# A change to a kernel

A Trainium2 kernel in raw Bass. Each change is traced through the code before it is run; then its result is given, and at the end why.

## The inputs

From the reference program:

~~~python
kernel_name = 'mk_conv_preact_d1_conv_nchw192_834165'
_drawn_inputs = setup_inputs
def setup_inputs(seed: int = 0):
    np.random.seed(seed)
    _w = jnp.asarray
    def _rec_inputs():
        import jax
        import jax.numpy as jnp
        _gk = jax.random.key(seed)
        x = -0.000357 + 1 * jax.random.normal(jax.random.fold_in(_gk, 1), (32, 192, 56, 56), jnp.float32)
        return x
    x = _rec_inputs()
    def _L0_conv_setup():
        import jax, jax.numpy as jnp
        import numpy as np
        B, CIN, H, W = (32, 192, 56, 56)
        COUT, K, PAD, STRIDE = (192, 3, 1, 1)
        key = jax.random.key(seed)
        k1, k2 = jax.random.split(key, 2)
        x = jax.random.normal(k1, (B, CIN, H, W), dtype=jnp.float32)
        weight = jax.random.normal(k2, (COUT, CIN * K * K), dtype=jnp.float32) * 0.02
        bias = jnp.zeros((COUT,), dtype=jnp.float32)
        return {'x': x, 'weight': weight, 'bias': bias}
    _L0_conv_all = _L0_conv_setup()
    _L0_conv_in = {k: v for k, v in _L0_conv_all.items() if k in ('weight', 'bias', )}
    del _L0_conv_all
    return {
        "x": x,
        "L0_conv_weight": _L0_conv_in["weight"],
        "L0_conv_bias": _L0_conv_in["bias"],
    }
def setup_inputs(seed=0):
    import zlib
    import numpy as np
    out = dict(_drawn_inputs(seed))
    spreads = {'L0_conv_bias': (0.0, 0.1)}
    factors = {}
    for name, (base, spread) in spreads.items():
        noise = np.random.default_rng([zlib.crc32(name.encode()), seed]).standard_normal(out[name].shape)
        drawn = base * np.exp(spread * noise) if base else spread * noise
        out[name] = jnp.asarray(drawn.astype(out[name].dtype))
    for name, factor in factors.items():
        out[name] = (out[name] * factor).astype(out[name].dtype)
    return out
~~~

## The kernel

This version passes the check below. Parts that the changes do not touch are left out, as marked.

~~~python
from contextlib import ExitStack
import numpy as np
import concourse.bass as bass
from concourse import mybir
F32 = mybir.dt.float32
F16 = mybir.dt.float16
BF16 = mybir.dt.bfloat16
I32 = mybir.dt.int32
ALU = mybir.AluOpType
ACT = mybir.ActivationFunctionType
AX = mybir.AxisListType
P = 128
IMAGES, CH, H, W = 32, 192, 56, 56
REST = CH - P
GROUPS, EPS = 32, 1e-5
# ... lines 16 to 18 left out
PAIRS = IMAGES // 2
OUT = 4
POINTS = OUT + 2
TILES = (4, 3, 4, 3)
STEPS = len(TILES)
FIRST_ROW = [OUT * sum(TILES[:j]) for j in range(STEPS)]
MAXT = max(TILES)
WP = W + 2
assert OUT * sum(TILES) == H
SLOT = {1: 0, 3: 1, 2: 2, 4: 3, 0: 4, 5: 5}
STAGES, CHAINS = POINTS // 2, 2
A, B, R = 0, 1, 2
V_SCALE = 32.0
# ... lines 32 to 34 left out
FORWARD = {R: 0, A: 1, B: 2}
# ... lines 36 to 41 left out
def preact_conv(nc, x, w_rows, w_cols, bias, matrices, identity, out):
    with ExitStack() as ctx:
        def sb(name, shape, dt=F32):
            return ctx.enter_context(nc.sbuf_tensor(name, shape, dt))
        def sem(name):
            return ctx.enter_context(nc.semaphore(name))
        xt = sb("xt", [P, 2, 3, H + 2, W])
        diff = sb("diff", [P, MAXT, OUT, W])
        quad = sb("quad", [P, MAXT, 2, W])
        v = sb("v", [P, MAXT, POINTS, W])
        va = sb("va", [P, 2, 2, 2, MAXT, POINTS, WP], F16)
        vr = sb("vr", [P, 2, MAXT, POINTS, WP], F16)
# ... lines 54 to 60 stand in the diff
        us = sb("us", [P, POINTS, CH], F16)
        mats = sb("mats", [P, 4, P])
        ident = sb("ident", [P, P])
        ones = sb("ones", [P, P])
        zeros = sb("zeros", [P, W])
        biases = sb("biases", [P, 2])
        unscale = sb("unscale", [P, 2])
        scales = sb("scales", [P, 4, 2])
        diag = sb("diag", [P, 2, P])
        row_scale = sb("row_scale", [P, CH])
        unread = sb("unread", [P, H * W], BF16)
# ... lines 72 to 94 stand in the diff
        WIDE = TAPS * CH
        wr = [flat[:, i * WIDE:(i + 1) * WIDE] for i in (0, 1)]
        wc = [flat[:, i * WIDE:(i + 1) * WIDE].rearrange("p (i k o) -> p i k o", i=3, k=KX)
              for i in (2, 3)]
        PLANE = KX * CH
        u = [flat[:, at:at + 4 * PLANE].rearrange("p (s n) -> p s n", s=4) for at in (0, 4 * WIDE)]
        low_rest = st[:, 1].rearrange("p i a t s c -> p (i a t s c)")[:, 0:POINTS * PLANE]\
            .rearrange("p (s k o) -> p s k o", s=POINTS, k=KX)
        ps = ctx.enter_context(nc.psum_tensor("ps", [P, 8, 512], F32))
        STAT = 3 * CHAINS
        x_loaded = [[sem(f"x_loaded{p}{t}") for t in range(3)] for p in range(2)]
        rows_loaded = sem("rows_loaded")
        cols_loaded = [sem("cols_loaded0"), sem("cols_loaded1")]
        ident_loaded = sem("ident_loaded")
        const_loaded = sem("const_loaded")
        cleared = sem("cleared")
        set_dve = sem("set_dve")
        diag_ready = sem("diag_ready")
        spread_out = sem("spread_out")
        weights_summed = sem("weights_summed")
        planes_ready = sem("planes_ready")
# ... lines 116 to 135 stand in the diff
        stacked = [[sem(f"stacked{p}{i}") for i in (0, 1)] for p in (0, 1)]
        products = sem("products")
        copied = [sem(f"copied{t}") for t in range(3)]
        halved = sem("halved")
        rowed = [sem(f"rowed{t}") for t in range(3)]
        finished = [sem(f"finished{t}") for t in range(3)]
        y_stored = [[sem(f"y_stored{p}{t}") for t in range(3)] for p in range(2)]
# ... lines 143 to 149 stand in the diff
            g0, g2 = (wc[c][:, i].rearrange("p k o -> p (k o)") for i in (0, 2))
            for slots, planes, f in ((slice(0, 4, 2), u[c][:, 0:4:2], -1.0 / 6),
                                     (slice(1, 4, 2), u[c][:, 1:4:2], 1.0 / 24),
                                     (SLOT[0], g0, 0.25), (SLOT[5], g2, 0.125)):
                to = "p s k o -> p s (k o)" if isinstance(slots, slice) else "p k o -> p (k o)"
                yield high_[:, slots].rearrange(to), low_[:, slots].rearrange(to), planes, f
        block = ctx.enter_context(nc.Block())
        @block.sync
        def _(sp):
            def load(first, par, t):
                if t != R:
                    sp.dma_start(xt[:, par, t, 1:H + 1],
                                 x[bass.ds(first + t, 1), 0:P].rearrange("n c h w -> (n c) h w"))\
                      .then_inc(x_loaded[par][t], 16)
                else:
                    for i in (0, 1):
                        sp.dma_start(xt[i * REST:(i + 1) * REST, par, R, 1:H + 1],
                                     x[bass.ds(first + i, 1), P:CH].rearrange("n c h w -> (n c) h w"))\
                          .then_inc(x_loaded[par][R], 16)
            def store(first, par, t, j):
                rows = slice(FIRST_ROW[j], FIRST_ROW[j] + OUT * TILES[j])
                held = slice(rows.start + 1, rows.stop + 1)
                if t != R:
                    sp.dma_start(out[bass.ds(first + t, 1), 0:P, rows].rearrange("n c h w -> (n c) h w"),
                                 xt[:, par, t, held]).then_inc(y_stored[par][t], 16)
                else:
                    for i in (0, 1):
                        sp.dma_start(out[bass.ds(first + i, 1), P:CH, rows].rearrange("n c h w -> (n c) h w"),
                                     xt[i * REST:(i + 1) * REST, par, t, held]).then_inc(y_stored[par][t], 16)
            def stack(j, sp_):
                n = TILES[j] * POINTS * WP
                for i in (0, 1):
                    mine = slice(i * REST, (i + 1) * REST)
                    high = vr[mine, 0].rearrange("p t s c -> p (t s c)")
                    low = vr[mine, 1].rearrange("p t s c -> p (t s c)")
                    s1 = st[:, sp_, i, 0].rearrange("p t s c -> p (t s c)")
                    s2 = st[:, sp_, i, 1].rearrange("p t s c -> p (t s c)")
                    sp.dma_start(s1[0:REST, 0:n], high[:, 0:n]).then_inc(stacked[sp_][i], 16)
                    sp.dma_start(s1[REST:P, 0:n], low[:, 0:n]).then_inc(stacked[sp_][i], 16)
                    sp.dma_start(s2[0:REST, 0:n], high[:, 0:n]).then_inc(stacked[sp_][i], 16)
                    sp.dma_start(s2[REST:P, 0:n - 1], high[:, 1:n]).then_inc(stacked[sp_][i], 16)
            sp.dma_start(wr[0], w_rows[0:P]).then_inc(rows_loaded, 16)
            for i in (0, 1):
                sp.dma_start(wr[1][i * REST:(i + 1) * REST], w_rows[P:CH]).then_inc(rows_loaded, 16)
            sp.dma_start(ident[:], identity).then_inc(ident_loaded, 16)
            sp.dma_start(wc[0], w_cols[0:P]).then_inc(cols_loaded[0], 16)
            for t in (A, B, R):
                load(0, 0, t)
            for i in (0, 1):
                sp.dma_start(wc[1][i * REST:(i + 1) * REST], w_cols[P:CH]).then_inc(cols_loaded[1], 16)
            sp.dma_start(mats[:], matrices).then_inc(const_loaded, 16)
            sp.dma_start(biases[:, 0:1], bias[0:P]).then_inc(const_loaded, 16)
            for i in (0, 1):
                sp.dma_start(biases[i * REST:(i + 1) * REST, 1:2], bias[P:CH]).then_inc(const_loaded, 16)
            for par in (0, 1):
                for t in (A, B, R):
                    sp.sem_inc(y_stored[par][t], CREDIT)
            sp.wait_ge(low_ready[R], 1)
            stack(0, 0)
            sp.wait_ge(weights_ready, 1)
            def body(m, first=False, last=False):
                for par in (0, 1):
                    final = last and par == 1
                    image = 4 * m + 2 * par
                    for j in range(STEPS):
# ... lines 215 to 235 stand in the diff
                sp.wait_ge(finished[t], STEPS * PAIRS)
                store(IMAGES - 2, 1, t, STEPS - 1)
            for par in (0, 1):
                for t in (A, B, R):
                    sp.wait_ge(y_stored[par][t], STEPS * UNIT_INC[t] * (PAIRS // 2) + CREDIT)
        @block.tensor
        def _(pe):
            def average(rnd):
                src = (split_mean, split_spread)[rnd]
                for at, mats_ in ((slice(0, 2), (AA, RA)), (slice(2, 4), (AR, RR))):
# ... lines 246 to 248 left out
                mm.then_inc(moments_out, 1)
            def stage_of_products(stage, t, j):
# ... lines 251 to 253 left out
                for chain in range(CHAINS):
# ... lines 255 to 266 left out
                    for i_term, (lhs, tile_of, which, kx) in enumerate(terms):
                        for i in images:
                            at = slice(0, P) if t != R else slice(i * REST, (i + 1) * REST)
                            mm = nc.tensor.matmul(ps[at, CHAINS * t + chain, 0:n * W], lhs, tile_of(i, which, kx),
                                                  start=(stage == 0 and i_term == 0),
                                                  stop=(i_term == len(terms) - 1), skip_group_check=stage > 0)
                mm.then_inc(products, 1)
            pe.wait_ge(cleared, 1)
            pe.wait_ge(diag_ready, 1)
            nc.tensor.matmul(ps[:, 0, 0:P], ones[:], diag[:, 0], start=True, stop=True)
# ... lines 277 to 283 stand in the diff
            pe.wait_ge(weights_ready, 1)
            def body(n, last=False):
                for j in range(STEPS):
                    k = STEPS * n + j
                    for stage in range(STAGES):
                        for t in (A, B, R):
# ... lines 290 to 299 stand in the diff
                            stage_of_products(stage, t, j)
            for n in range(PAIRS):
                body(n, last=n == PAIRS - 1)
        @block.scalar
        def _(act):
            def sum_x(p, par, t, m, at):
                act.wait_ge(x_loaded[par][t], UNIT_INC[t] * (m + 1))
                act.wait_ge(summed, SUMS * p + at)
                nc.scalar.activation(unread[:], x_flat(par, t), ACT.Copy, accum_out=total[:, t:t + 1])\
# ... lines 309 to 321 stand in the diff
                n = TILES[j]
                act.wait_ge(v_ready, 3 * k + FORWARD[t] + 1)
                to = va[:, j % 2, t, 0, 0:n] if t != R else vr[:, 0, 0:n]
                nc.scalar.mul(to[:, :, :, 1:1 + W].rearrange("p t s c -> p (t s) c"),
                              v[:, 0:n].rearrange("p t s c -> p (t s) c"), rstd[:, par, t:t + 1])\
                  .then_inc(high_ready, 1)
            def copy_stage(stage, k, t, j):
                n, c = TILES[j] * W, t // 2
                act.wait_ge(products, STEP_PRODUCTS * k + 3 * stage + t + 1)
                if stage == 0:
                    act.wait_ge(halved, 3 * k + t + 1)
                else:
# ... lines 334 to 356 stand in the diff
            act.wait_ge(weights_ready, 1)
            def body(m, first=False, last=False):
                for par in (0, 1):
                    final = last and par == 1
                    p, p_par = 2 * m + par + 1, 1 - par
                    for j in range(STEPS):
# ... lines 363 to 456 stand in the diff
            def link(ins):
# ... lines 458 to 485 stand in the diff
                                               ALU.mult, ALU.add)
# ... lines 487 to 492 stand in the diff
                  .then_inc(v_ready, 1)
            def low(k, t, par, j):
                n = TILES[j]
                dve.wait_ge(high_ready, 3 * k + FORWARD[t] + 1)
                src = va[:, j % 2, t] if t != R else vr
                view = lambda part_: src[:, part_, 0:n, :, 1:1 + W].rearrange("p t s c -> p (t s) c")
                nc.vector.scalar_tensor_tensor(view(1), v[:, 0:n].rearrange("p t s c -> p (t s) c"),
                                               rstd[:, par, t:t + 1], view(0), ALU.mult, ALU.subtract)\
                  .then_inc(low_ready[t], 1)
            def halve(k, t, j):
                n = TILES[j] * W
                dve.wait_ge(copied[t], STAGES * k + 3)
                nc.vector.scalar_tensor_tensor(rest[:, t, :, 0:n], prod[:, t, 0, :, 0:n], 2.0, prod[:, t, 1, :, 0:n],
                                               ALU.mult, ALU.subtract).then_inc(halved, 1)
            def rows(k, t, j):
# ... lines 508 to 529 stand in the diff
            nc.vector.memset(zeros[:], 0.0).then_inc(cleared, 1)
# ... lines 531 to 540 stand in the diff
            dve.sem_inc(halved, 3)
            dve.wait_ge(weights_summed, 2)
            link(nc.vector.tensor_scalar(scales[:, 1], scales[:, 0], LEAST, None, ALU.max))
            link(nc.vector.tensor_scalar(scales[:, 2].bitcast(I32), scales[:, 1].bitcast(I32), EXPONENT, None,
                                         ALU.bitwise_and))
            link(nc.vector.tensor_scalar(unscale[:], scales[:, 2], 1.0 / (U_SCALE * V_SCALE), None, ALU.mult))
            link(nc.vector.reciprocal(scales[:, 3], unscale[:]))
            dve.wait_ge(ident_loaded, 16)
            for c in (0, 1):
                link(nc.vector.tensor_scalar(diag[:, c], ident[:], scales[:, 3, c:c + 1], 1.0 / V_SCALE,
                                             ALU.mult, ALU.mult))
            dve.sem_inc(diag_ready, 1)
            dve.wait_ge(spread_out, 1)
            link(nc.vector.tensor_copy(row_scale[:, 0:P], ps[:, 0, 0:P]))
            link(nc.vector.tensor_copy(row_scale[:, P:CH], ps[:, 1, 0:REST]))
            def scale_weights(c):
                dve.wait_ge(cols_loaded[c], 16 * (c + 1))
                g = wc[c].rearrange("p i k o -> p (i k) o")
                link(nc.vector.tensor_tensor(g, g, row_scale[:].unsqueeze(1).to_broadcast([P, TAPS, CH]), ALU.mult))
            def transform_weights(c):
                g0, g1, g2 = (wc[c][:, i].rearrange("p k o -> p (k o)") for i in range(3))
                to = {i: u[c][:, SLOT[i]] for i in range(1, 5)}
                nc.vector.tensor_tensor(to[1], g0, g2, ALU.add)
# ... lines 564 to 571 stand in the diff
                for n, (high_, low_, planes, f) in enumerate(u_parts(c)):
                    if c == 1:
# ... lines 574 to 581 stand in the diff
            for high_, _, planes, f in u_parts(0):
                ins = nc.vector.tensor_scalar(high_, planes, f, None, ALU.mult)
            link(ins)
            weights_low_parts(0)
            scale_weights(1)
            transform_weights(1)
            dve.sem_inc(planes_ready, 1)
            weights_low_parts(1)
            for i in (0, 1):
                mine = slice(i * REST, (i + 1) * REST)
                nc.vector.tensor_copy(us[mine], low_rest[mine, :, i])
            link(nc.vector.tensor_copy(ul[:], low_rest[:, :, KX - 1]))
            dve.sem_inc(weights_ready, 1)
# ... lines 595 to 605 stand in the diff
                    p = 2 * m + par + 1
# ... lines 607 to 653 stand in the diff
                rows(STEPS * PAIRS - 1, t, STEPS - 1)
                add_x(STEPS * PAIRS - 1, t, 1, STEPS - 1)
def kernel(x, L0_conv_weight, L0_conv_bias):
    import concourse.bacc as bacc
# ... lines 658 to 673 left out
~~~

## The check

Each version is built for the chip and then run in the instruction-level simulator with its race detector on. The run must end, and the outputs must be finite and agree with the reference within bounds. A version can fail by a data race, a semaphore race, a deadlock, NaN or inf, wrong values, a read of memory that it has not written, or a refusal by the build. The simulator fills memory that was never written with NaN and refuses most reads of bytes that still belong to an earlier tile.

## Change 1, to the kernel above

~~~diff
--- before.py
+++ after.py
@@ -54,7 +54,7 @@
         st = sb("st", [P, 2, 2, 2, MAXT, POINTS, WP], F16)
         prod = sb("prod", [P, 3, STAGES, CHAINS, MAXT * W])
         rest = sb("rest", [P, 3, CHAINS, MAXT * W])
-        part = sb("part", [P, MAXT, OUT, W])
+        part = sb("part", [P, 2, MAXT, OUT, W])
         ua = sb("ua", [P, 2, POINTS, KX, CH], F16)
         ur = sb("ur", [P, POINTS, KX, CH], F16)
         ul = sb("ul", [P, POINTS, CH], F16)
@@ -72,23 +72,16 @@
         total = sb("total", [P, 3])
         neg_mean = sb("neg_mean", [P, 3])
         squares = sb("squares", [P, 3])
-        spread = sb("spread", [P, 3])
         dev = sb("dev", [P, 3])
-        neg_group = sb("neg_group", [P, 3])
-        group_mask = sb("group_mask", [P, 4])
         split_mean = sb("split_mean", [P, 4])
         split_spread = sb("split_spread", [P, 4])
-        mean4 = sb("mean4", [P, 4])
-        picked = sb("picked", [P, 4])
-        rstd4 = sb("rstd4", [P, 4])
-        ve = sb("ve", [P, 4])
-        sd = sb("sd", [P, 4])
-        r0 = sb("r0", [P, 4])
-        r1 = sb("r1", [P, 4])
-        half = sb("half", [P, 4])
-        three = sb("three", [P, 4])
-        zero = sb("zero", [P, 2])
-        per_channel = sb("per_channel", [P, 3])
+        mean = sb("mean", [P, 3])
+        mean_side = sb("mean_side", [P, 3])
+        ve = sb("ve", [P, 3])
+        sd = sb("sd", [P, 3])
+        eps = sb("eps", [P, 1])
+        r0 = sb("r0", [P, 3])
+        r1 = sb("r1", [P, 3])
         rstd = sb("rstd", [P, 2, 3])
         mean6 = sb("mean6", [P, 2, 3])
         flat = xt[:, 1, :, :, :].rearrange("p u h w -> p (u h w)")
@@ -116,20 +109,16 @@
         weights_high = sem("weights_high")
         weights_ready = sem("weights_ready")
         summed = sem("summed")
-        means_split = sem("means_split")
         moments_out = sem("moments_out")
-        means_ready = sem("means_ready")
+        centred = sem("centred")
+        mean_ready = sem("mean_ready")
         spread_ready = sem("spread_ready")
         var_ready = sem("var_ready")
         sd_ready = sem("sd_ready")
-        inverse_ready = sem("inverse_ready")
-        stat_pool = sem("stat_pool")
-        pool_set = sem("pool_set")
+        stat_dve = sem("stat_dve")
         rstd_ready = sem("rstd_ready")
-        sp_passed = sem("sp_passed")
-        pool_passed = sem("pool_passed")
-        mean_ready = sem("mean_ready")
         diffed = sem("diffed")
+        quaded = sem("quaded")
         v_ready = sem("v_ready")
         high_ready = sem("high_ready")
         low_ready = [sem(f"low_ready{t}") for t in range(3)]
@@ -143,7 +132,7 @@
         STACK_INC = 4 * 16
         UNIT_INC = [16, 16, 32]
         STEP_PRODUCTS = 3 * STAGES
-        SUMS = 9
+        SUMS, CENTRED = 10, 7
         CREDIT = 16
         def u_parts(c):
             high_, low_ = (ua[:, 0], ua[:, 1]) if c == 0 else (ur[:], low_rest)
@@ -215,21 +204,20 @@
                         k = 8 * m + 4 * par + j
                         if not (final and j == STEPS - 1):
                             sp.wait_ge(low_ready[R], k + 2)
-                            sp.sem_inc(sp_passed, 1)
                             if not (first and (par, j) == (0, 0)):
                                 sp.wait_ge(products, STEP_PRODUCTS * k)
-                            sp.sem_inc(sp_passed, 1)
                             stack((j + 1) % STEPS, (j + 1) % 2)
-                        if not (first and (par, j) == (0, 0)):
-                            for t in (A, B, R):
-                                sp.wait_ge(finished[t], k)
-                                sp.sem_inc(sp_passed, 1)
-                                store(image - (2 if j == 0 else 0), par if j else 1 - par, t, (j - 1) % STEPS)
-                        if j == 0 and not final:
-                            for t in (A, B, R):
-                                sp.wait_ge(y_stored[1 - par][t], STEPS * UNIT_INC[t] * (m + par) + CREDIT)
-                                sp.sem_inc(sp_passed, 1)
-                                load(image + 2, 1 - par, t)
+                        def finish(*units):
+                            if not (first and (par, j) == (0, 0)):
+                                for t in units:
+                                    sp.wait_ge(finished[t], k)
+                                    store(image - (2 if j == 0 else 0), par if j else 1 - par, t, (j - 1) % STEPS)
+                            if j == 0 and not final:
+                                for t in units:
+                                    sp.wait_ge(y_stored[1 - par][t], STEPS * UNIT_INC[t] * (m + par) + CREDIT)
+                                    load(image + 2, 1 - par, t)
+                        finish(A, B)
+                        finish(R)
             for m in range(PAIRS // 2):
                 body(m, first=m == 0, last=m == PAIRS // 2 - 1)
             for t in (A, B, R):
@@ -277,7 +265,7 @@
             nc.tensor.matmul(ps[:, 1, 0:REST], ones[0:REST], diag[0:REST, 1, 0:REST], start=True, stop=True)\
               .then_inc(spread_out, 1)
             pe.wait_ge(const_loaded, 64)
-            pe.wait_ge(means_split, 1)
+            pe.wait_ge(summed, 7)
             average(0)
             pe.wait_ge(spread_ready, 1)
             average(1)
@@ -290,10 +278,10 @@
                             if stage == 0 and t != R:
                                 pe.wait_ge(low_ready[t], k + 1)
                                 pe.wait_ge(stacked[j % 2][t], STACK_INC * (2 * n + j // 2 + 1))
-                            if (j, stage, t) == (2, 0, A) and not last:
-                                pe.wait_ge(means_split, n + 2)
+                            if (j, stage, t) == (1, 2, B) and not last:
+                                pe.wait_ge(summed, SUMS * (n + 1) + 7)
                                 average(0)
-                            if (j, stage, t) == (2, 1, B) and not last:
+                            if (j, stage, t) == (2, 1, R) and not last:
                                 pe.wait_ge(spread_ready, n + 2)
                                 average(1)
                             pe.wait_ge(copied[t], STAGES * k + stage + 1)
@@ -309,13 +297,52 @@
                   .then_inc(summed, 1)
                 act.wait_ge(summed, SUMS * p + at + 1)
                 nc.scalar.mul(neg_mean[:, t:t + 1], total[:, t:t + 1], -1.0 / (H * W)).then_inc(summed, 1)
+            def split_means(p):
+                nc.scalar.mul(split_mean[:, 0:2], total[:, 0:2], -1.0 / (H * W))
+                for i in (0, 1):
+                    mine = slice(i * REST, (i + 1) * REST)
+                    ins = nc.scalar.mul(split_mean[mine, 2 + i:3 + i], total[mine, 2:3], -1.0 / (H * W))
+                ins.then_inc(summed, 1)
             def sum_squares(p, par, t, at):
                 act.wait_ge(summed, SUMS * p + at)
                 nc.scalar.activation(unread[:], x_flat(par, t), ACT.Square, bias=neg_mean[:, t:t + 1],
                                      accum_out=squares[:, t:t + 1]).then_inc(summed, 1)
+            def centre(p, par):
+                act.wait_ge(moments_out, 2 * p + 1)
+                nc.scalar.mul(mean[:, 0:2], ps[:, STAT, 0:2], -1.0).then_inc(centred, 1)
+                for i in (0, 1):
+                    mine = slice(i * REST, (i + 1) * REST)
+                    nc.scalar.mul(mean[mine, 2:3], ps[mine, STAT, 2 + i:3 + i], -1.0).then_inc(centred, 1)
+                act.wait_ge(centred, CENTRED * p + 3)
+                nc.scalar.mul(mean_side[:], mean[:], float(W)).then_inc(centred, 1)
+                nc.scalar.mul(mean6[:, par], mean[:], 6.0)
+                for t in (R, A, B):
+                    ins = nc.scalar.activation(xt[:, par, t, 0:H + 2:H + 1],
+                                               zeros[:].unsqueeze(1).to_broadcast([P, 2, W]),
+                                               ACT.Identity, bias=mean[:, t:t + 1])
+                ins.then_inc(mean_ready, 1)
+                act.wait_ge(centred, CENTRED * p + 4)
+                for t in (A, B, R):
+                    nc.scalar.activation(dev[:, t:t + 1], neg_mean[:, t:t + 1], ACT.Square,
+                                         bias=mean_side[:, t:t + 1], scale=float(W)).then_inc(centred, 1)
             def x_flat(par, t):
                 return xt[:, par, t, 1:H + 1].rearrange("p h w -> p (h w)")
+            def split_spreads(p):
+                act.wait_ge(summed, SUMS * p + 10)
+                act.wait_ge(centred, CENTRED * (p + 1))
+                for t, mine, at in ((A, slice(0, P), 0), (B, slice(0, P), 1),
+                                    (R, slice(0, REST), 2), (R, slice(REST, P), 3)):
+                    ins = nc.scalar.activation(split_spread[mine, at:at + 1], squares[mine, t:t + 1], ACT.Identity,
+                                               bias=dev[mine, t:t + 1])
+                ins.then_inc(spread_ready, 1)
             def deviation(p):
+                act.wait_ge(moments_out, 2 * p + 2)
+                for at, mine, col in ((slice(0, 2), slice(0, P), slice(0, 2)),
+                                      (slice(2, 3), slice(0, REST), slice(2, 3)),
+                                      (slice(2, 3), slice(REST, P), slice(3, 4))):
+                    ins = nc.scalar.activation(ve[mine, at], ps[mine, STAT + 1, col], ACT.Identity,
+                                               bias=eps[mine], scale=1.0 / (H * W))
+                ins.then_inc(var_ready, 1)
                 act.wait_ge(var_ready, p + 1)
                 nc.scalar.activation(sd[:], ve[:], ACT.Sqrt).then_inc(sd_ready, 1)
             def high(k, t, par, j):
@@ -334,23 +361,23 @@
                     act.wait_ge(rowed[t], k + 1)
                 nc.scalar.mul(prod[:, t, stage, :, 0:n], ps[:, CHAINS * t:CHAINS * (t + 1), 0:n], unscale[:, c:c + 1])\
                   .then_inc(copied[t], 1)
-            act.wait_ge(cleared, 1)
+            act.wait_ge(cleared, 7)
             nc.scalar.activation(sd[:, 0:1], ones[:, 0:1], ACT.Sqrt)
             act.wait_ge(rows_loaded, 48)
             for c in (0, 1):
                 nc.scalar.activation(wr[c], wr[c], ACT.Abs, accum_out=scales[:, 0, c:c + 1]).then_inc(weights_summed, 1)
             sum_x(0, 0, A, 0, 0)
             sum_x(0, 0, B, 0, 2)
-            sum_squares(0, 0, A, 4)
-            sum_x(0, 0, R, 0, 5)
-            sum_squares(0, 0, B, 7)
-            sum_squares(0, 0, R, 8)
+            sum_x(0, 0, R, 0, 4)
+            split_means(0)
+            for t in (A, B, R):
+                sum_squares(0, 0, t, 7 + t)
+            centre(0, 0)
+            split_spreads(0)
             act.wait_ge(planes_ready, 1)
             for high_, _, planes, f in u_parts(1):
                 nc.scalar.mul(high_, planes, f).then_inc(weights_high, 1)
             deviation(0)
-            act.wait_ge(cleared, 4)
-            act.wait_ge(const_loaded, 64)
             act.wait_ge(rstd_ready, 1)
             for t in (R, A, B):
                 high(0, t, 0, 0)
@@ -363,94 +390,46 @@
                         k = 8 * m + 4 * par + j
                         ahead = not (final and j == STEPS - 1)
                         jn, par_n = (j + 1) % STEPS, (par + (j + 1) // STEPS) % 2
-                        copy_stage(0, k, A, j)
+                        stats = j if not final else None
+                        if stats == 2:
+                            centre(p, p_par)
                         if ahead:
                             if jn == 0:
                                 act.wait_ge(rstd_ready, p + 1)
                             for i in (0, 1):
                                 act.wait_ge(stacked[j % 2][i], STACK_INC * (4 * m + 2 * par + j // 2 + 1))
                             high(k + 1, R, par_n, jn)
-                        if j == 1 and not final:
+                        copy_stage(0, k, A, j)
+                        if stats == 1:
                             sum_x(p, p_par, B, m + par, 2)
-                        if j == 2 and not final:
-                            sum_squares(p, p_par, R, 8)
+                        if stats == 2:
+                            sum_squares(p, p_par, B, 8)
                         copy_stage(0, k, B, j)
                         copy_stage(0, k, R, j)
-                        if j == 1 and not final:
-                            sum_squares(p, p_par, A, 4)
                         if ahead:
                             high(k + 1, A, par_n, jn)
+                        if stats == 2:
+                            sum_squares(p, p_par, R, 9)
+                            split_spreads(p)
                         copy_stage(1, k, A, j)
+                        if stats == 1:
+                            sum_x(p, p_par, R, m + par, 4)
+                            split_means(p)
                         copy_stage(1, k, B, j)
-                        if j == 1 and not final:
-                            sum_x(p, p_par, R, m + par, 5)
+                        if stats == 2:
+                            deviation(p)
                         copy_stage(1, k, R, j)
-                        if j == 2 and not final:
-                            deviation(p)
                         if ahead:
                             high(k + 1, B, par_n, jn)
                         copy_stage(2, k, A, j)
-                        if j == 1 and not final:
-                            sum_squares(p, p_par, B, 7)
+                        if stats == 1:
+                            sum_squares(p, p_par, A, 7)
                         copy_stage(2, k, B, j)
-                        if j == 0 and not final:
+                        if stats == 0:
                             sum_x(p, p_par, A, m + par, 0)
                         copy_stage(2, k, R, j)
             for m in range(PAIRS // 2):
                 body(m, first=m == 0, last=m == PAIRS // 2 - 1)
-        @block.gpsimd
-        def _(pool):
-            CHAIN = 13
-            def link(ins, p, i):
-                ins.then_inc(stat_pool, 1)
-                pool.wait_ge(stat_pool, CHAIN * p + i)
-            def split(to, src):
-                nc.gpsimd.tensor_tensor(to[:, 0:3], src[:], group_mask[:, 0:3], ALU.mult)
-                return nc.gpsimd.tensor_tensor(to[:, 3:4], src[:, 2:3], group_mask[:, 3:4], ALU.mult)
-            def pick(to, src, p, i):
-                link(nc.gpsimd.tensor_tensor(picked[:], src[:], group_mask[:], ALU.mult), p, i)
-                nc.gpsimd.tensor_tensor(to[:, 0:2], picked[:, 0:2], zero[:], ALU.add)
-                link(nc.gpsimd.tensor_tensor(to[:, 2:3], picked[:, 2:3], picked[:, 3:4], ALU.add), p, i + 1)
-            def split_means(p):
-                pool.wait_ge(summed, SUMS * p + 7)
-                split(split_mean, neg_mean).then_inc(means_split, 1)
-            def group_spread(p, par):
-                pool.wait_ge(means_ready, p + 1)
-                pick(neg_group, mean4, p, 1)
-                pool.sem_inc(pool_passed, 1)
-                for t in (R, A, B):
-                    nc.gpsimd.tensor_scalar(xt[:, par, t, 0:H + 2:H + 1],
-                                            zeros[:].unsqueeze(1).to_broadcast([P, 2, W]),
-                                            neg_group[:, t:t + 1], None, ALU.subtract)
-                nc.gpsimd.tensor_scalar(mean6[:, par], neg_group[:], -6.0, None, ALU.mult).then_inc(mean_ready, 1)
-                link(nc.gpsimd.tensor_tensor(dev[:], neg_mean[:], neg_group[:], ALU.subtract), p, 3)
-                link(nc.gpsimd.tensor_tensor(dev[:], dev[:], dev[:], ALU.mult), p, 4)
-                pool.wait_ge(summed, SUMS * (p + 1))
-                link(nc.gpsimd.tensor_tensor(spread[:], squares[:], per_channel[:], ALU.mult), p, 5)
-                link(nc.gpsimd.tensor_tensor(spread[:], spread[:], dev[:], ALU.add), p, 6)
-                split(split_spread, spread).then_inc(spread_ready, 1)
-            def group_rstd(p, par):
-                pool.wait_ge(inverse_ready, p + 1)
-                nc.gpsimd.tensor_tensor(r1[:], ve[:], r0[:], ALU.mult)
-                link(nc.gpsimd.tensor_scalar(half[:], r0[:], 0.5 * V_SCALE, None, ALU.mult), p, 7)
-                link(nc.gpsimd.tensor_tensor(r1[:], r1[:], r0[:], ALU.mult), p, 8)
-                link(nc.gpsimd.tensor_tensor(r1[:], three[:], r1[:], ALU.subtract), p, 9)
-                link(nc.gpsimd.tensor_tensor(rstd4[:], half[:], r1[:], ALU.mult), p, 10)
-                link(nc.gpsimd.tensor_tensor(picked[:], rstd4[:], group_mask[:], ALU.mult), p, 11)
-                link(nc.gpsimd.tensor_tensor(rstd[:, par, 0:2], picked[:, 0:2], zero[:], ALU.add), p, 12)
-                link(nc.gpsimd.tensor_tensor(rstd[:, par, 2:3], picked[:, 2:3], picked[:, 3:4], ALU.add), p, 13)
-                pool.sem_inc(rstd_ready, 1)
-            def statistics(p, par):
-                split_means(p)
-                group_spread(p, par)
-                group_rstd(p, par)
-            for tile_, value in ((three, 3.0), (zero, 0.0), (per_channel, 1.0 / (H * W))):
-                nc.gpsimd.memset(tile_[:], value).then_inc(pool_set, 1)
-            pool.wait_ge(pool_set, 3)
-            pool.wait_ge(cleared, 6)
-            statistics(0, 0)
-            for p in range(1, PAIRS):
-                statistics(p, p % 2)
         @block.vector
         def _(dve):
             setup_steps = [0]
@@ -458,28 +437,45 @@
                 setup_steps[0] += 1
                 ins.then_inc(set_dve, 1)
                 dve.wait_ge(set_dve, setup_steps[0])
-            def group_means(p):
-                dve.wait_ge(moments_out, 2 * p + 1)
-                nc.vector.tensor_copy(mean4[:], ps[:, STAT, 0:4]).then_inc(means_ready, 1)
-            def group_variances(p):
-                dve.wait_ge(moments_out, 2 * p + 2)
-                nc.vector.tensor_scalar(ve[:], ps[:, STAT + 1, 0:4], EPS, None, ALU.add).then_inc(var_ready, 1)
-            def group_inverse(p):
-                dve.wait_ge(sd_ready, p + 1)
-                nc.vector.reciprocal(r0[:], sd[:]).then_inc(inverse_ready, 1)
+            def inverse(p, step):
+                par = p % 2
+                if step == 1:
+                    dve.wait_ge(sd_ready, p + 1)
+                else:
+                    dve.wait_ge(stat_dve, 3 * p + step - 1)
+                if step == 1:
+                    nc.vector.reciprocal(r0[:], sd[:]).then_inc(stat_dve, 1)
+                if step == 2:
+                    nc.vector.tensor_tensor(r1[:], ve[:], r0[:], ALU.mult).then_inc(stat_dve, 1)
+                if step == 3:
+                    nc.vector.scalar_tensor_tensor(r1[:], r1[:], -0.5 * V_SCALE, r0[:], ALU.mult, ALU.mult)\
+                      .then_inc(stat_dve, 1)
+                if step == 4:
+                    nc.vector.scalar_tensor_tensor(rstd[:, par], r1[:], 1.5 * V_SCALE, r0[:], ALU.add, ALU.mult)\
+                      .then_inc(rstd_ready, 1)
             def differences(k, t, par, j):
                 n, top = TILES[j], FIRST_ROW[j]
+                if (k, t) != (0, R):
+                    dve.wait_ge(v_ready, 3 * k + FORWARD[t])
                 g = xt[:, par, t, top:top + OUT * n + 2]
                 nc.vector.tensor_tensor(diff[:, 0:n].rearrange("p t i c -> p (t i c)"),
                                         g[:, 2:OUT * n + 2].rearrange("p h c -> p (h c)"),
-                                        g[:, 0:OUT * n].rearrange("p h c -> p (h c)"), ALU.subtract)
+                                        g[:, 0:OUT * n].rearrange("p h c -> p (h c)"), ALU.subtract)\
+                  .then_inc(diffed, 1)
+            def quads(k, t, par, j):
+                n, top = TILES[j], FIRST_ROW[j]
+                g = xt[:, par, t, top:top + OUT * n + 2]
                 d12 = g[:, 1:1 + OUT * n].rearrange("p (t i) c -> p t (i c)", i=OUT)[:, :, 0:2 * W]
                 d34 = g[:, 1:1 + OUT * n].rearrange("p (t i) c -> p t (i c)", i=OUT)[:, :, 2 * W:4 * W]
                 nc.vector.scalar_tensor_tensor(quad[:, 0:n].rearrange("p t i c -> p t (i c)"), d12, -4.0, d34,
-                                               ALU.mult, ALU.add).then_inc(diffed, 1)
+                                               ALU.mult, ALU.add).then_inc(quaded, 1)
             def transform(k, t, par, j):
                 n = TILES[j]
                 dve.wait_ge(diffed, 3 * k + FORWARD[t] + 1)
+                if t != R:
+                    dve.wait_ge(low_ready[(R, A)[t]], k + 1)
+                elif k:
+                    dve.wait_ge(low_ready[B], k)
                 d01 = diff[:, 0:n, 0:2].rearrange("p t i c -> p t (i c)")
                 d23 = diff[:, 0:n, 2:4].rearrange("p t i c -> p t (i c)")
                 nc.vector.scalar_tensor_tensor(v[:, 0:n, 4:6].rearrange("p t i c -> p t (i c)"), d01, -4.0, d23,
@@ -487,6 +483,7 @@
                 for i, sign in ((3, ALU.add), (4, ALU.subtract)):
                     nc.vector.scalar_tensor_tensor(v[:, 0:n, SLOT[i]], diff[:, 0:n, 1], 2.0, diff[:, 0:n, 2],
                                                    ALU.mult, sign)
+                dve.wait_ge(quaded, 3 * k + FORWARD[t] + 1)
                 nc.vector.scalar_tensor_tensor(v[:, 0:n, SLOT[1]], quad[:, 0:n, 1], mean6[:, par, t:t + 1],
                                                quad[:, 0:n, 0], ALU.add, ALU.add)
                 nc.vector.tensor_tensor(v[:, 0:n, SLOT[2]], quad[:, 0:n, 1], quad[:, 0:n, 0], ALU.subtract)\
@@ -508,22 +505,23 @@
                 n = TILES[j]
                 dve.wait_ge(copied[t], STAGES * k + 4)
                 dve.wait_ge(halved, 3 * k + t + 4)
-                if t != A:
-                    dve.wait_ge(finished[t - 1], k + 1)
+                if t == R:
+                    dve.wait_ge(finished[A], k + 1)
                 tiles = lambda src: src[:, 0:n * W].rearrange("p (t c) -> p t c", c=W)
                 plus1, minus2 = (tiles(prod[:, t, 1, c]) for c in (0, 1))
                 plus0, minus5 = (tiles(prod[:, t, 2, c]) for c in (0, 1))
                 minus1, plus2 = (tiles(rest[:, t, c]) for c in (0, 1))
-                nc.vector.tensor_tensor(part[:, 0:n, 0], plus0, plus2, ALU.add)
-                nc.vector.scalar_tensor_tensor(part[:, 0:n, 1], minus2, 2.0, minus1, ALU.mult, ALU.add)
-                nc.vector.scalar_tensor_tensor(part[:, 0:n, 2], plus2, 4.0, plus1, ALU.mult, ALU.add)
-                nc.vector.scalar_tensor_tensor(part[:, 0:n, 3], minus5, 8.0, minus1, ALU.mult, ALU.add)\
+                to = part[:, t % 2, 0:n]
+                nc.vector.tensor_tensor(to[:, :, 0], plus0, plus2, ALU.add)
+                nc.vector.scalar_tensor_tensor(to[:, :, 1], minus2, 2.0, minus1, ALU.mult, ALU.add)
+                nc.vector.scalar_tensor_tensor(to[:, :, 2], plus2, 4.0, plus1, ALU.mult, ALU.add)
+                nc.vector.scalar_tensor_tensor(to[:, :, 3], minus5, 8.0, minus1, ALU.mult, ALU.add)\
                   .then_inc(rowed[t], 1)
             def add_x(k, t, par, j):
                 n = TILES[j]
                 y = xt[:, par, t, FIRST_ROW[j] + 1:FIRST_ROW[j] + 1 + OUT * n].rearrange("p h w -> p (h w)")
                 dve.wait_ge(rowed[t], k + 2)
-                nc.vector.scalar_tensor_tensor(y, part[:, 0:n].rearrange("p t i c -> p (t i c)"),
+                nc.vector.scalar_tensor_tensor(y, part[:, t % 2, 0:n].rearrange("p t i c -> p (t i c)"),
                                                biases[:, t // 2:t // 2 + 1], y, ALU.add, ALU.add)\
                   .then_inc(finished[t], 1)
             nc.vector.memset(ones[:], 1.0).then_inc(cleared, 1)
@@ -531,10 +529,9 @@
             for tile_ in (va[:].rearrange("p a b c t s w -> p (a b c t s) w"),
                           vr[:].rearrange("p c t s w -> p (c t s) w")):
                 nc.vector.memset(tile_[:, :, 0:WP:WP - 1], 0.0).then_inc(cleared, 1)
-            nc.vector.memset(group_mask[:], 1.0).then_inc(cleared, 1)
-            dve.wait_ge(cleared, 5)
-            nc.vector.memset(group_mask[REST:P, 2:3], 0.0)
-            nc.vector.memset(group_mask[0:REST, 3:4], 0.0).then_inc(cleared, 1)
+            nc.vector.memset(eps[:], EPS).then_inc(cleared, 1)
+            nc.vector.memset(split_mean[:], 0.0).then_inc(cleared, 1)
+            nc.vector.memset(split_spread[:], 0.0).then_inc(cleared, 1)
             for t in (A, B, R):
                 dve.sem_inc(copied[t], 1)
                 dve.sem_inc(rowed[t], 1)
@@ -564,8 +561,6 @@
                 link(nc.vector.scalar_tensor_tensor(to[3], g2, 4.0, g0, ALU.mult, ALU.add))
                 nc.vector.tensor_tensor(to[2], to[1], g1, ALU.subtract)
                 link(nc.vector.scalar_tensor_tensor(to[4], g1, -2.0, to[3], ALU.mult, ALU.add))
-                if c == 1:
-                    group_means(0)
                 nc.vector.tensor_tensor(to[1], to[1], g1, ALU.add)
                 link(nc.vector.scalar_tensor_tensor(to[3], g1, 2.0, to[3], ALU.mult, ALU.add))
             def weights_low_parts(c):
@@ -574,8 +569,8 @@
                         dve.wait_ge(weights_high, n + 1)
                     ins = nc.vector.scalar_tensor_tensor(low_, planes, f, high_, ALU.mult, ALU.subtract)
                     if (c, n) == (1, 0):
-                        group_variances(0)
-                        group_inverse(0)
+                        for step in (1, 2, 3, 4):
+                            inverse(0, step)
                 link(ins)
             scale_weights(0)
             transform_weights(0)
@@ -595,11 +590,12 @@
             dve.wait_ge(const_loaded, 64)
             dve.wait_ge(mean_ready, 1)
             for t in (R, A, B):
-                if t != R:
-                    dve.wait_ge(low_ready[(R, A)[t]], 1)
                 differences(0, t, 0, 0)
+                quads(0, t, 0, 0)
                 transform(0, t, 0, 0)
                 low(0, t, 0, 0)
+            differences(1, R, 0, 1)
+            quads(1, R, 0, 1)
             def body(m, first=False, last=False):
                 for par in (0, 1):
                     final = last and par == 1
@@ -607,47 +603,49 @@
                     for j in range(STEPS):
                         k = 8 * m + 4 * par + j
                         ahead, behind = not (final and j == STEPS - 1), not (first and (par, j) == (0, 0))
+                        further = not (final and j >= STEPS - 2)
                         following = (par + (j + 1) // STEPS) % 2, (j + 1) % STEPS
+                        second = (par + (j + 2) // STEPS) % 2, (j + 2) % STEPS
                         before = (par if j else 1 - par), (j - 1) % STEPS
+                        stats = not final and j == 2
                         if ahead:
-                            if j == STEPS - 1:
-                                dve.wait_ge(mean_ready, p + 1)
-                            differences(k + 1, R, *following)
                             transform(k + 1, R, *following)
                         if behind:
                             rows(k - 1, A, before[1])
-                        if ahead:
-                            low(k + 1, R, *following)
-                        if behind:
+                            rows(k - 1, B, before[1])
                             add_x(k - 1, A, *before)
-                        if j == 2 and not final:
-                            group_means(p)
                         if ahead:
                             differences(k + 1, A, *following)
+                            low(k + 1, R, *following)
+                            quads(k + 1, A, *following)
                             transform(k + 1, A, *following)
                         if behind:
-                            rows(k - 1, B, before[1])
-                        if ahead:
-                            low(k + 1, A, *following)
-                        if behind:
                             add_x(k - 1, B, *before)
-                        if j == 2 and not final:
-                            group_variances(p)
+                            rows(k - 1, R, before[1])
                         if ahead:
                             differences(k + 1, B, *following)
-                        if behind:
-                            rows(k - 1, R, before[1])
-                        if ahead:
+                            low(k + 1, A, *following)
+                            quads(k + 1, B, *following)
                             transform(k + 1, B, *following)
                         if behind:
                             add_x(k - 1, R, *before)
-                        if j == 2 and not final:
-                            group_inverse(p)
                         halve(k, A, j)
                         if ahead:
                             low(k + 1, B, *following)
                         halve(k, B, j)
+                        if stats:
+                            inverse(p, 1)
+                            inverse(p, 2)
                         halve(k, R, j)
+                        if stats:
+                            inverse(p, 3)
+                        if further:
+                            if j == STEPS - 2:
+                                dve.wait_ge(mean_ready, p + 1)
+                            differences(k + 2, R, *second)
+                            quads(k + 2, R, *second)
+                        if stats:
+                            inverse(p, 4)
             for m in range(PAIRS // 2):
                 body(m, first=m == 0, last=m == PAIRS // 2 - 1)
             for t in (A, B, R):
~~~

### Trace

1. Hunks in order.
   - `part` gains a factor of 2. Group tiles are replaced by `mean`, `mean_side`, `eps` and [P,3] tiles.
   - Semaphores: `centred`, `stat_dve`, `quaded` arrive; `means_split`, `means_ready`, `inverse_ready`, `stat_pool`, `pool_set` and the `passed` pair go. `SUMS` becomes 10, `CENTRED` 7.
   - Sync: `finish(A, B)`, then `finish(R)`.
   - TensorE: `average(0)` waits `summed` and sits at (1,2,B); `average(1)` sits at (2,1,R).
   - ScalarE: gains `split_means`, `centre`, `split_spreads` and the variance; `high(R)` comes before `copy_stage(0,k,A)`.
   - The Pool block goes.
   - VectorE: `inverse` steps, split differences/quads, `part` by `t % 2`, new memsets, differences of R two steps ahead.

2. Space. Bytes per partition: xt 77952, diff 3584, quad 1792, v 5376, va 22272, vr 5568, st 22272, prod 16128, rest 5376, part 7168. With KX=3, ua 13824, ur 6912, ul and us 2304 each. The remaining large ones (mats, ident, ones, diag, row_scale, unread, zeros) add about 11.4 KB. The total is near 204300 against about 208 KiB usable, so it fits by about 8 KB.

3. `cleared`: ones, zeros, va, vr, eps, split_mean, split_spread make 7. ScalarE waits 7 before any read of `zeros`, `eps` or partial write of the split tiles. All increments come from VectorE. TensorE's wait for 1 covers `ones`, the first memset.

4. `summed` per unit: three `sum_x` at 2 each give 6, `split_means` gives 7, squares give 10. For p=1: A at j=0 waits 10; at j=1, B waits 12, R waits 14 and 15, split reaches 17, squares A waits 17; at j=2, B waits 18 and R 19, reaching 20. `split_spreads` waits 20. Setup uses 0, 2, 4, then 7+t, the same counts. `total` of R is complete at 15, which was waited on before its `neg_mean`, so `split_means` reads finished data. TensorE waits `SUMS*(n+1)+7` = 17 for n=0. Matches.

5. `centred`: three mean copies, `mean_side`, three `dev` make 7. The waits 7p+3, 7p+4 and 7(p+1) match. Is `neg_mean` complete for `dev`? `moments_out` at 2p+1 follows `average(0)`, which followed `summed` 10p+7. Yes.

6. Arithmetic. `neg_mean` averages to minus the group mean, so `mean` negates it; border rows get zeros + mean and `mean6` gets 6·mean, as before. `dev` = (W·neg_mean + W·mean)², and W² = 3136 = H·W, so squares + dev, scaled by 1/(H·W), equals the old spread. The removed mask kept column 2 on partitions 0..63 and column 3 on 64..127; the new slices do the same, and unwritten halves are the memset zeros. Inverse: r1 = -16·ve·r0², then (r1+48)·r0 = 0.5·32·r0·(3 - ve·r0²). Equal.

7. Do the PSUM statistics banks collide? Bank 6 is read in `centre` after `moments_out`; the next `average(0)` waits for a later `summed` of that same in-order engine. Bank 7 is read in `deviation`; the next `average(1)` waits a later `spread_ready`. Products use banks 0..5. The Trainium skill's PSUM page asks for guards by bank, and these are.

8. `split_mean` rewrite for p+1 follows `centre(p)`, which waited TensorE's first average; `split_spread` rewrite follows `deviation(p)`. `ve` and `sd` rewrite follows ScalarE's wait on `rstd_ready` p+1, after VectorE read them. Inverse steps wait 3p+1, 3p+2, 3p+3 on `stat_dve`, three increments per unit. Closed.

9. `v`, `diff`, `quad`. For k=0: R; A's differences wait `v_ready` 1; B's wait 2; `differences(1,R)` waits 3. A middle trip k=5: `differences(7,R)` waits 21, all transforms through unit step 6, also the last readers of `quad`. `transform(6,R)` waits `low_ready[B]` 6, meaning `low(5,B)` is done; that low waited `high_ready`, so both readers of `v` are finished. A and B wait `low_ready` of R and A at k+1. `quaded` 3k+FORWARD+1 matches order R, A, B. At the last unit `further` is false from j=2, so no step past the end is read.

10. Does the two-ahead R read see altered rows? At j=0 it reads from row FIRST_ROW[2]=28; by then `add_x` has touched nothing beyond the preceding step. `add_x(k-1)` modifies up to row FIRST_ROW[j], and `differences(k)` and its quads were issued earlier on the same engine, ahead of the `rows(k-1)` whose `rowed` increment `add_x(k-1)` waits for. At j=2 the read crosses to the other parity and waits `mean_ready` p+1. That follows ScalarE's three `x_loaded` waits and the border writes. Closed.

11. Border writes for unit p into the old parity: its last VectorE reads precede `v_ready` counts ScalarE has already waited for. Loads and stores use rows 1..56. For p=1 the region was the weight scratch, finished at `weights_ready`, which ScalarE waits.

12. `part`. A and R share slot 0. `rows(k,R)` waits `finished[A]` k+1, and `add_x(A)` is issued earlier in body and tail. `rows(k,A)` waits `halved` 3k+4, and `halve(k,A)` follows `add_x(k-1,R)`. `rows(k,B)` waits `halved` 3k+5, whose halve follows `add_x(k-1,B)`. Shapes [P,n,W] agree.

13. `high(k+1,R)` early: it rewrites `vr` after waiting for `stack(k)` on both images, count 4m+2par+j//2+1. The term lines of the products are left out, but of step k's products the old position only waited for the stage-0 A products, so the move removes no R product ordering within step k.

14. Cycles at j=2? ScalarE `centre` needs `average(0)` in j=1, whose `summed` 10p+7 comes after `copy_stage(1,k,A)`; TensorE before (1,2,B) needs just that copy. `average(1)` at (2,1,R) needs `spread_ready`, issued before the stage-1 copies, after `high(k+1,A)`, which needs only the VectorE transform. `copy_stage(1,k,B)` needs `rows(k-1,B)`, early on VectorE. Then `deviation`, `high(k+1,B)`, `low(k+1,B)`, and `inverse(p,1)` follow; no wait points back. `rstd_ready` p+1 is needed only at j=3.

15. Setup: `centre(0)` needs `diag_ready`, `const_loaded` and `summed` 7, all before `planes_ready`; `inverse(0,1)` needs `sd_ready` after ScalarE's free-running `weights_high` muls. Sync: loads at j=0 need `finished` k and stores; the stack of step k+1 is already issued. `passed` counters had no printed waiter.

16. Forecast: each count and reuse closes. The riskiest new access is `differences(k+2,R)` reading the next unit early, closed by `dve.wait_ge(mean_ready, p + 1)`. The version should pass.

Verdict before the run: it passes the check (chance of passing: 87 in 100).

### Result

The version passed the check. It also gave the right result on a Trainium2 chip.

## Why change 1 passed

A near version failed with a data race:

~~~text
PsumBankConflict: PSUM bank conflict (core 0): Activation READ(ps) and the earlier DVE READ(ps) both use PSUM bank 7, partitions 0-31, and nothing orders them: the earlier instruction is DVE instruction #40 and engine Activation is only synchronized with DVE instructions through #37.
Prior Instruction I-26885 : DVE TensorScalarPtr out=[dt.float32@ve_set+2:[[3, 64], [1, 1]]] in=[dt.float32@ps_set+3586:[[4096, 64], [1, 1]], 0.00031887755102040814, 0.00001] op0=AluOpType.mult reverse0=False op1=AluOpType.add reverse1=False apply_transpose=False is_tensor_scalar_addr=False is_scalar_tensor_tensor=False is_tensor_tensor_scan=False negate_second_output=False  update:S[stat_dve]++1
[cut]
~~~

From that version to this one (the hunks that bear on the fault; 7 others are left out):

~~~diff
--- before.py
+++ after.py
@@ -339,7 +341,9 @@
                                       (slice(2, 3), slice(0, REST), slice(2, 3)),
                                       (slice(2, 3), slice(REST, P), slice(3, 4))):
-                    ins = nc.scalar.activation(sd[mine, at], ps[mine, STAT + 1, col], ACT.Sqrt,
+                    ins = nc.scalar.activation(ve[mine, at], ps[mine, STAT + 1, col], ACT.Identity,
                                                bias=eps[mine], scale=1.0 / (H * W))
-                ins.then_inc(sd_ready, 1)
+                ins.then_inc(var_ready, 1)
+                act.wait_ge(var_ready, p + 1)
+                nc.scalar.activation(sd[:], ve[:], ACT.Sqrt).then_inc(sd_ready, 1)
             def high(k, t, par, j):
                 n = TILES[j]
@@ -434,16 +438,11 @@
                 ins.then_inc(set_dve, 1)
                 dve.wait_ge(set_dve, setup_steps[0])
-            def variances(p):
-                dve.wait_ge(moments_out, 2 * p + 2)
-                for at, mine, col in ((slice(0, 2), slice(0, P), slice(0, 2)),
-                                      (slice(2, 3), slice(0, REST), slice(2, 3)),
-                                      (slice(2, 3), slice(REST, P), slice(3, 4))):
-                    nc.vector.tensor_scalar(ve[mine, at], ps[mine, STAT + 1, col], 1.0 / (H * W), EPS,
-                                            ALU.mult, ALU.add).then_inc(stat_dve, 1)
             def inverse(p, step):
                 par = p % 2
-                dve.wait_ge(stat_dve, 6 * p + 2 + step)
                 if step == 1:
                     dve.wait_ge(sd_ready, p + 1)
+                else:
+                    dve.wait_ge(stat_dve, 3 * p + step - 1)
+                if step == 1:
                     nc.vector.reciprocal(r0[:], sd[:]).then_inc(stat_dve, 1)
                 if step == 2:
@@ -560,5 +570,4 @@
                     ins = nc.vector.scalar_tensor_tensor(low_, planes, f, high_, ALU.mult, ALU.subtract)
                     if (c, n) == (1, 0):
-                        variances(0)
                         for step in (1, 2, 3, 4):
                             inverse(0, step)
@@ -622,6 +633,4 @@
                         if ahead:
                             low(k + 1, B, *following)
-                        if stats:
-                            variances(p)
                         halve(k, B, j)
                         if stats:
~~~

The riskiest place is the statistics result in PSUM bank 7 (`STAT + 1`). In this version only ScalarE reads it: `deviation` copies `ps[mine, STAT + 1, col]` into `ve` in SBUF and increments `var_ready`. The Sqrt then reads `ve`, and VectorE reaches `ve` only after `sd_ready`. The next `average(1)` waits for a later `spread_ready`, which ScalarE issues after those reads.

The near version had two readers. ScalarE ran Sqrt straight from bank 7, while VectorE's `variances` ran `tensor_scalar` from the same bank after waiting only for `moments_out`. Both followed TensorE, and for the reported pair nothing ordered one after the other. The message names the DVE instruction: input offset 3586 = 7·512 + 2 over 64 partitions, multiplied by 1/3136 with 0.00001 added, which is the `slice(0, REST)` case. The ScalarE instruction is likely one of the Sqrt reads.

The deciding rule stands in the message and on the PSUM page: two engines may not use one bank and quadrant at once, and two reads count. The page gives a hardware error and wrong data when they really overlap. The near version on a chip: not run.

The trace in hindsight. The forecast was right. Step 7 decided it for the banks: bank 6 is read in `centre`, bank 7 in `deviation`, and each next average waits on a later ScalarE increment. It did not say that VectorE reads neither bank, which is the property that the near version lacked; the printed code bears it out.

The recount agrees: seven `cleared`, `summed` 17 and 20, seven `centred`, three `stat_dve` per unit, `differences(7,R)` at 21, row 28, about 204300 bytes.

Steps 7 and 13 lean partly on left-out lines of `average` and of the product terms. The pass settles those for the simulator, and the chip result was right.

To carry over. When statistics work moves between ScalarE and VectorE, list every engine that reads each PSUM bank: two engines' reads of one bank and quadrant that both wait only on TensorE's increment still conflict. Check that one engine copies the value to SBUF, or that a semaphore orders the two readers.
